# A change to a kernel

A Trainium2 kernel in raw Bass. Each change is traced through the code before it is run; then its result is given, and at the end why.

## The inputs

From the reference program:

~~~python
kernel_name = 'mk_early_fusion_embed_d1_tok_img768_r4_630dcc'
~~~

The reference program's inputs, by name, type and shape:

~~~text
x: float32 [16, 3, 128, 128]
x_txt: int32 [16, 128]
L0_tok_ln_weight: float32 [3840]
L0_tok_ln_bias: float32 [3840]
L0_tok_proj_weight: float32 [192, 3840]
L0_tok_proj_bias: float32 [192]
L0_txt_wte: float32 [50257, 192]
L0_txt_W_proj: float32 [512, 192]
L0_txt_ln_w: float32 [192]
L0_txt_ln_b: float32 [192]
L0_txt_W_val: float32 [512, 192]
L0_txt_W_out: float32 [192, 512]
L0_txt_trace0: float32 [8, 64, 64]
L0_attn_qkv_w: float32 [576, 192]
L0_attn_proj_w: float32 [192, 192]
L0_attn_proj_b: float32 [192]
L0_attn_rand_matrix: float32 [12, 16, 32]
L0_ffn_weight_t: int8 [192, 192]
L0_ffn_bias: float32 [192]
~~~

## The kernel

This version passes the check below. Parts that the changes do not touch are left out, as marked.

~~~python
from contextlib import ExitStack
import concourse.bass as bass
from concourse import mybir
ALU = mybir.AluOpType
ACT = mybir.ActivationFunctionType
AX = mybir.AxisListType
F32 = mybir.dt.float32
BF16 = mybir.dt.bfloat16
I32 = mybir.dt.int32
I8 = mybir.dt.int8
B, CH, IMG = 16, 3, 128
PATCH = 16
NW = IMG // PATCH
WIN = PATCH + 2
ROWS = CH * WIN
PIX = ROWS * WIN
PCH = -(-PIX // 128)
PK = PATCH * PATCH * 5 * CH
SEQ = 128
SPB = 8
TT = SEQ // SPB
D = 192
DA, DB = 128, D - 128
NHT, DT = 8, 64
HT = NHT * DT
NH, DH, M = 12, 16, 32
G = 3
HG = NH // G
GD, GM = HG * DH, HG * M
GO = GD + HG
NP = NW * NW
KB = PK // 8
ZB = PATCH // 2 * CH * WIN
TOK = NP + SEQ
PAIRS = B // 2
PT = 2 * TOK
EPS = 1e-5
ATT_EPS = 1e-12
ACT_SCALE = 0.02
EFF_SCALE = 0.02 * 0.01
LR, DECAY = 0.1, 0.99
MAGIC = 1.5 * 2.0 ** 23
def early_fusion_embed(nc, x, x_txt, ln_weight, ln_bias, proj_weight, proj_bias, wte, W_proj, ln_w, ln_b,
                       W_val, W_out, trace0, qkv_w, att_proj_w, att_proj_b, rand_matrix, ffn_w, ffn_b, out):
    with ExitStack() as ctx:
        def sb(name, shape, dt=F32):
            return ctx.enter_context(nc.sbuf_tensor(name, shape, dt))
        def sem(name):
            return ctx.enter_context(nc.semaphore(name))
        bank = [ctx.enter_context(nc.psum_tensor(f"bank{i}", [128, 512], F32)) for i in range(8)]
        ident = sb("ident", [128, 128])
        identb = sb("identb", [128, 128], BF16)
        ones = sb("ones", [128, 128])
        half = sb("half", [128, 16])
# ... lines 55 to 61 left out
        wvoT_a, wvoT_b = sb("wvoT_a", [DA, 2 * D]), sb("wvoT_b", [DB + 1, 2 * D])
        headmask = sb("headmask", [128, GD])
        rnd = sb("rnd", [128, G, M])
        bdq, bdk = sb("bdq", [128, G, GM]), sb("bdk", [128, G, GM])
        ffn8_a, ffn8_b = sb("ffn8_a", [DA, D // 4], I32), sb("ffn8_b", [DB, D // 4], I32)
        ffnw_a, ffnw_b = sb("ffnw_a", [DA, D], BF16), sb("ffnw_b", [DB + 1, D], BF16)
        fbias = sb("fbias", [128, D])
# ... lines 69 to 73 left out
        rows = sb("rows", [128, (TT + 2) * D + TT * (D + 1)])
        tok = rows[:, 0:(TT + 2) * D].rearrange("p (t d) -> p t d", d=D)
        xh = rows[:, (TT + 2) * D:(TT + 2) * D + TT * (D + 1)].rearrange("p (t d) -> p t d", d=D + 1)
        H = rows[:, 0:PAIRS * 3 * D].rearrange("p (t d) -> p t d", d=D)
# ... lines 78 to 94 left out
        mult = sb("mult", [128, PIX])
# ... lines 96 to 122 left out
        xn = cut(128, 3 * D).rearrange("p (t d) -> p t d", t=3)
        xT_a, xT_b = cut(DA, PT), cut(DB + 1, PT)
        Sq = cut(128, G * PT).rearrange("p (g n) -> p g n", g=G)
        Sk = cut(128, G * PT).rearrange("p (g n) -> p g n", g=G)
        qf = cut(128, G * PT).rearrange("p (g n) -> p g n", g=G)
        kf = cut(128, 3 * G * GM).rearrange("p (t n) -> p t n", t=3)
        vt = cut(128, 2 * G * (GD + 1)).rearrange("p (i g n) -> p i g n", i=2, g=G)
        vp = cut(128, 2 * G * (GD + 1)).rearrange("p (g i n) -> p g i n", g=G, i=2)
        kvm = cut(128, 2 * G * GO).rearrange("p (g i n) -> p g i n", g=G, i=2)
        rden = cut(128, 3 * NH).rearrange("p (t g h) -> p t g h", t=3, g=G)
        orow = cut(128, 3 * D).rearrange("p (t d) -> p t d", t=3)
        oT_a, oT_b = cut(DA, PT), cut(DB + 1, PT)
        xn2 = cut(128, 3 * D)
        hb = cut(128, 3 * D).rearrange("p (t d) -> p t d", t=3)
        st1, mv1 = cut(128, 18).rearrange("p (t s) -> p t s", t=3), cut(128, 6).rearrange("p (t s) -> p t s", t=3)
        st2, mv2 = cut(128, 18).rearrange("p (t s) -> p t s", t=3), cut(128, 6).rearrange("p (t s) -> p t s", t=3)
        ve1, rs1, ve2, rs2 = cut(128, 3), cut(128, 3), cut(128, 3), cut(128, 3)
        assert at[0] <= 14400 - NW * D
        q8 = sb("q8", [128, 3 * D + 1], BF16)
        qT_a, qT_b = sb("qT_a", [DA, PT], BF16), sb("qT_b", [DB + 1, PT], BF16)
# ... lines 143 to 159 left out
        ts_ready, tr_ready, xh_ready = sem("ts_ready"), sem("tr_ready"), sem("xh_ready")
        xh_set, xhT_zeroed = sem("xh_set"), sem("xhT_zeroed")
        tt_mm, tt_evac, c_mm, cs_ready = sem("tt_mm"), sem("tt_evac"), sem("c_mm"), sem("cs_ready")
        chain_mm, chain_ready = sem("chain_mm"), sem("chain_ready")
        xc_ready, xsq_ready, pv_ready, pr_ready = sem("xc_ready"), sem("xsq_ready"), sem("pv_ready"), sem("pr_ready")
        px_mm, px_evac, pm_mm, hp_ready, cbc_ready = (
            sem("px_mm"), sem("px_evac"), sem("pm_mm"), sem("hp_ready"), sem("cbc_ready"))
        cbc_mm = sem("cbc_mm")
        passed = sem("passed")
        xc_padded = sem("xc_padded")
        regrouped = [sem(f"regrouped{p}") for p in range(PAIRS)]
        tx_mm, tx_evac = sem("tx_mm"), sem("tx_evac")
        const_ready = sem("const_ready")
        ln1_stats, ln1_mv, ln1_ve, ln1_rstd, xn_ready = (
            sem("ln1_stats"), sem("ln1_mv"), sem("ln1_ve"), sem("ln1_rstd"), sem("xn_ready"))
        ln2_stats, ln2_mv, ln2_ve, ln2_rstd = sem("ln2_stats"), sem("ln2_mv"), sem("ln2_ve"), sem("ln2_rstd")
        xn2_ready, xr_ready, q8_ready, hb_ready = sem("xn2_ready"), sem("xr_ready"), sem("q8_ready"), sem("hb_ready")
        xT_mm, b6_evac, b7_evac = sem("xT_mm"), sem("b6_evac"), sem("b7_evac")
        qk_mm, k_copied, k_squared, q_split = sem("qk_mm"), sem("k_copied"), sem("k_squared"), sem("q_split")
        lg_mm, exp_done = sem("lg_mm"), sem("exp_done")
        v_mm, kv_mm, kvm_ready = sem("v_mm"), sem("kv_mm"), sem("kvm_ready")
        out_mm, rden_ready, o_ready, oT_mm = sem("out_mm"), sem("rden_ready"), sem("o_ready"), sem("oT_mm")
# ... lines 182 to 187 stand in the diff
        junk3 = junk[:].rearrange("p (r s) -> p r s", s=WIN)
        RINGS = [(0.0, 0, 0), (1.0, 1, 0), (1.0, 0, 1), (3.0, 1, 1), (4.0, 2, 1), (4.0, 1, 2), (5.0, 2, 2)]
        SHIFT = [(0, 0), (0, -1), (0, 1), (-1, 0), (1, 0)]
        def window(t4, dy, dx, rows=PATCH):
            return t4[:, :, 1 + dy:1 + dy + rows, 1 + dx:1 + dx + PATCH]
        def rows_of(col, t):
            lo = (SEQ, 0, 2 * SEQ)[t]
            return col[:, lo:lo + 128]
        def batches():
            yield "wqk", [(wqk[:, g, 0:DA], g * 128) for g in range(G)], wqkT_a[:, :]
            yield "wqk", [(wqk[:, g, DA:D], g * 128) for g in range(G)], wqkT_b[0:DB, :]
# ... lines 199 to 210 left out
        EARLY = list(batches())
# ... lines 212 to 215 left out
                  wfT[:, :, DA:D]) for k, lo in ((0, ZB), (1, 0))]
        LATE_BANK = (1, 4, 2, 3)
        TEXT_AT = {3: (0, 1), 7: tuple(range(2, PAIRS - 1))}
        def steps(eng, step):
            step(0, (True, False, False))
# ... lines 221 to 248 stand in the diff
            def load(dst, src, name):
                sp.dma_start(dst, src).then_inc(ld[name], 16)
            def row(t):
                return t.rearrange("(a k) -> a k", a=1)
            def load_pw(k):
                sl = slice(k * PK // 4, (k + 1) * PK // 4)
                sp.dma_start(pw_a[:, sl], proj_weight[0:DA, sl]).then_inc(ldpwa[k], 16)
            load(idx[:, 0:TT], x_txt.rearrange("b (s t) -> (b s) t", t=TT), "idx")
            load(norm[:, 0, :], ln_weight.rearrange("(p k) -> p k", p=128), "norm")
            sp.wait_ge(idx_zeroed, 1)
# ... lines 259 to 281 left out
            sp.wait_ge(xp_zeroed, 4)
# ... lines 283 to 294 left out
            load(fbias[:, :], row(ffn_b).broadcast_to([128, D]), "fbias")
            load(wvoT_b[DB:DB + 1, D:2 * D], row(att_proj_b), "aob")
            for b in range(B):
                if b == 0:
                    sp.wait_ge(hp_ready, NW)
                lo = (b % 2) * NP
                sp.dma_start(H[lo:lo + NP, 3 * (b // 2), :],
                             HP[b::B, :, :]).then_inc(regrouped[b // 2], 16)
# ... lines 303 to 320 stand in the diff
            for k in range(2):
                act.dma_start(wqk[k * GD:(k + 1) * GD, :, :],
                              qkv_w[k * D:(k + 1) * D, :].rearrange("(g p) d -> p g d", p=GD)).then_inc(ld["wqk"], 16)
            norm_rows(act, 1)
            for n, (what, src, dst) in enumerate(EARLY):
                act.wait_ge(wt_mm, n + 1)
                parts, cols = dst.shape
                if what == "tr0":
                    nc.scalar.mul(dst, bank[n % 2][0:parts, 0:cols], DECAY).then_inc(wt_evac, 1)
                else:
                    nc.scalar.copy(dst, bank[n % 2][0:parts, 0:cols]).then_inc(wt_evac, 1)
# ... lines 332 to 380 left out
            def step(s, on):
                def key_features(*tiles):
                    for t in tiles:
                        act.wait_ge(lg_mm, 6 * s - 6 + t + 1)
                        nc.scalar.activation(kf[:, t, :], bank[2 + t % 2][:, 0:G * GM], ACT.Exp).then_inc(exp_done, 1)
                def query_features(*groups):
                    for g in groups:
                        act.wait_ge(lg_mm, 6 * s - 6 + 3 + g + 1)
                        nc.scalar.activation(qf[:, g, :], bank[2 + (3 + g) % 2][:, 0:PT],
                                             ACT.Exp).then_inc(exp_done, 1)
# ... lines 391 to 409 left out
                if on[0]:
                    for g in range(G + 1):
                        if g < G:
# ... lines 413 to 415 left out
                            nc.scalar.copy(Sq[0:GD, g, :], z[0:GD, 0:PT]).then_inc(q_split, 1)
                        if g > 0:
                            act.wait_ge(k_copied, 3 * s + g)
                            nc.scalar.activation(Sk[0:GD, g - 1, :], Sk[GD:128, g - 1, :],
                                                 ACT.Square).then_inc(k_squared, 1)
                    act.wait_ge(v_mm, s + 1)
                    for i in range(2):
                        nc.scalar.copy(vp[i * NP:(i + 1) * NP, :, i, 0:GD],
                                       bank[0][i * NP:(i + 1) * NP, 0:D].rearrange("p (g n) -> p g n", g=G))
                    nc.scalar.copy(vt[:, 0, :, 0:GD], bank[0][:, D:2 * D].rearrange("p (g n) -> p g n", g=G))
                    nc.scalar.copy(vt[:, 1, :, 0:GD],
                                   bank[1][:, 0:D].rearrange("p (g n) -> p g n", g=G)).then_inc(rows_freed, 1)
# ... lines 428 to 439 stand in the diff
            def link(ins):
                chain[0] += 1
                ins.then_inc(pool_done, 1)
                pool.wait_ge(pool_done, chain[0])
            nc.gpsimd.memset(idx[:, TT:TT + 2], 0).then_inc(idx_zeroed, 1)
# ... lines 445 to 460 left out
            nc.gpsimd.memset(half[:, :], -0.5).then_inc(half_ready, 1)
# ... lines 462 to 466 left out
            for g in range(TT // 4):
                pool.wait_ge(ts_ready, 4 * g + 4)
                sl = slice(4 * g, 4 * g + 4)
# ... lines 470 to 487 left out
            for w in range(NW):
                pool.wait_ge(pv_ready, w + 1)
                link(nc.gpsimd.tensor_scalar(pve[:, w:w + 1], pvar[:, w:w + 1], EPS, None, ALU.add))
                nc.gpsimd.tensor_tensor(prs[:, w:w + 1], pve[:, w:w + 1], half[:, 0:1], ALU.pow).then_inc(pr_ready, 1)
            pool.wait_ge(ld["fbias"], 16)
            fb3 = fbias[:, :].rearrange("p (a d) -> p a d", a=1).broadcast_to([128, 3, D])
            def step(s, on):
                if on[0]:
                    wait_apart(pool, ln1_mv, s + 1)
                    nc.gpsimd.tensor_scalar(ve1, mv1[:, :, 1], EPS, None, ALU.add).then_inc(ln1_ve, 1)
                    pool.wait_ge(ln1_ve, s + 1)
                    nc.gpsimd.tensor_tensor(rs1, ve1, half[:, 0:3], ALU.pow).then_inc(ln1_rstd, 1)
                if on[2]:
                    wait_apart(pool, ln2_mv, s - 1)
                    nc.gpsimd.tensor_scalar(ve2, mv2[:, :, 1], EPS, None, ALU.add).then_inc(ln2_ve, 1)
                    pool.wait_ge(ln2_ve, s - 1)
# ... lines 504 to 509 stand in the diff
            def link(ins):
                chain[0] += 1
                ins.then_inc(dve_done, 1)
                dve.wait_ge(dve_done, chain[0])
            nc.vector.memset(xp[:, :, 0:1], 0.0).then_inc(xp_zeroed, 1)
# ... lines 515 to 679 left out
            nc.vector.tensor_tensor(wfT[:, :, DA:D], wfT[:, :, DA:D],
                                    bank[LATE_BANK[3]][:, :].rearrange("p (j d) -> p j d", d=DB),
                                    ALU.add).then_inc(wfT_ready, 1)
# ... lines 683 to 693 left out
                    attention_constants()
            patch_out(NW - 1)
            nc.vector.memset(vt[:, :, :, GD:GD + 1], 1.0)
            link(nc.vector.memset(vp[:, :, :, :], 0.0))
            for i in range(2):
# ... lines 699 to 704 stand in the diff
                        dve.wait_ge(regrouped[s], 32)
                    wait_apart(dve, tx_evac, s + 1)
                    Hs = H[:, bass.ds(3 * s, 3), :]
                    for t in range(3):
                        nc.vector.bn_stats(st1[:, t, :], Hs[:, t, :]).then_inc(ln1_stats, 1)
                    wait_apart(dve, ln1_stats, 3 * s + 3)
                    for t in range(3):
                        ins = nc.vector.bn_aggr(mv1[:, t, :], st1[:, t, :])
                    ins.then_inc(ln1_mv, 1)
                if on[0]:
                    dve.wait_ge(ln1_rstd, s + 1)
                    for t in range(3):
                        ins = nc.vector.tensor_scalar(xn[:, t, :], Hs[:, t, :], mv1[:, t, 0:1], rs1[:, t:t + 1],
                                                      ALU.subtract, ALU.mult)
                    ins.then_inc(xn_ready, 1)
                if on[2]:
# ... lines 721 to 737 stand in the diff
                    wait_apart(dve, rows_freed, freed(s, on, "proj"))
                    for t in range(3):
                        nc.vector.bn_stats(st2[:, t, :], Hp[:, t, :]).then_inc(ln2_stats, 1)
                if on[2]:
                    wait_apart(dve, ln2_stats, 3 * s - 3)
                    for t in range(3):
                        ins = nc.vector.bn_aggr(mv2[:, t, :], st2[:, t, :])
                    ins.then_inc(ln2_mv, 1)
                if on[0]:
                    for g in range(G):
                        dve.wait_ge(qk_mm, 3 * s + g + 1)
                        z = bank[4 + g % 2]
                        nc.vector.tensor_copy(Sk[GD:128, g, :], z[GD:128, 0:PT]).then_inc(k_copied, 1)
                def quantise():
                    dve.wait_ge(ln2_rstd, s - 1)
                    for t in range(3):
                        ins = nc.vector.tensor_scalar(xn2[:, t * D:(t + 1) * D], Hp[:, t, :], mv2[:, t, 0:1],
                                                      rs2[:, t:t + 1], ALU.subtract, ALU.mult)
                    ins.then_inc(xn2_ready, 1)
                    dve.wait_ge(xn2_ready, s - 1)
                    nc.vector.tensor_scalar(xn2, xn2, 1.0 / ACT_SCALE, MAGIC, ALU.mult, ALU.add).then_inc(xr_ready, 1)
                    dve.wait_ge(xr_ready, 2 * s - 3)
# ... lines 760 to 788 stand in the diff
                    for i in range(2):
                        own = slice(i * NP, (i + 1) * NP)
                        ins = nc.vector.reciprocal(rden[own, 0], patches[own, :, i, GD:GO])
                    ins.then_inc(rden_ready, 1)
                    dve.wait_ge(rden_ready, 2 * s - 1)
                    for t in (1, 2):
                        over_sum(orow[:, t, :], 128, rden[:, t], texts[:, t - 1])
                    dve.wait_ge(rden_ready, 2 * s)
                    for i in range(2):
# ... lines 798 to 813 stand in the diff
                                                   scalar=EFF_SCALE, in1=hb[:, 0:2, :], op0=ALU.mult, op1=ALU.add)
                    nc.vector.scalar_tensor_tensor(out=Hp[:, 2, :], in0=bank[1][:, 0:D], scalar=EFF_SCALE,
                                                   in1=hb[:, 2, :], op0=ALU.mult, op1=ALU.add).then_inc(rows_freed, 1)
                if on == (True, True, False):
# ... lines 818 to 823 stand in the diff
                n = src.shape[0]
                return nc.tensor.transpose(dst, src, idt[lo:lo + n, lo:lo + n])
            def spread(n):
                if n >= 3:
                    pe.wait_ge(bc_read, n - 2 if n < 6 else n)
# ... lines 829 to 835 left out
            def early(n):
                what, src, dst = EARLY[n]
# ... lines 838 to 906 left out
            def accumulate(dst, pairs):
                for n, (a, b) in enumerate(pairs):
                    ins = nc.tensor.matmul(dst, a, b, start=(n == 0), stop=(n == len(pairs) - 1))
                return ins
# ... lines 911 to 915 left out
            def chain_b():
# ... lines 917 to 919 left out
                for j in range(4):
                    sl = slice(j * 128, (j + 1) * 128)
# ... lines 922 to 971 left out
            pe.wait_ge(ffnw_ready, 1)
            pe.wait_ge(hp_ready, NW)
            pe.wait_ge(px_evac, 2 * NW)
            def turn_rows(what, dst_sem):
                for k, (lo, hi) in enumerate(((0, DA), (DA, D))):
# ... lines 977 to 982 stand in the diff
                def key_logits(*tiles):
# ... lines 984 to 997 stand in the diff
                    key_logits(0, 1)
                if on[2]:
                    pe.wait_ge(o_ready, s - 1)
                    pe.wait_ge(kvm_ready, s - 1)
                    pe.wait_ge(b7_evac, freed(s, on, "proj") - 1)
                    turn_rows(orow, oT_mm)
                if on[1]:
                    key_logits(2)
                    query_logits(0)
                if on[2]:
                    pe.wait_ge(b6_evac, freed6(s, on, "proj"))
# ... lines 1009 to 1018 stand in the diff
                        pe.wait_ge(b6_evac, freed6(s, on, "v") - 1)
                        pe.wait_ge(b7_evac, freed(s, on, "v") - 1)
                    turn_rows(xn, xT_mm)
                    if first:
                        text_rows(PAIRS - 1)
                if on[1]:
                    query_logits(1, 2)
                if on[0]:
                    pe.wait_ge(b6_evac, freed6(s, on, "v"))
                    pe.wait_ge(b7_evac, freed(s, on, "v"))
                    for g in range(G):
                        if g == 2:
                            pe.wait_ge(k_copied, 3 * s + 1)
                            pe.wait_ge(q_split, 3 * s + 1)
                        sl = slice(g * 128, (g + 1) * 128)
                        accumulate(bank[4 + g % 2][:, 0:PT],
                                   [(wqkT_a[:, sl], xT_a), (wqkT_b[:, sl], xT_b)]).then_inc(qk_mm, 1)
                if on[1]:
# ... lines 1037 to 1050 stand in the diff
                    else:
                        pe.wait_ge(rows_freed, freed(s, on, "v") - 1)
                    for t in range(3):
# ... lines 1054 to 1107 stand in the diff
_OUT = ((B, TOK, D), "float32")
def kernel(**inputs):
    import numpy as _np
    import concourse.bacc as _bacc
    from concourse import mybir as _mybir
# ... lines 1113 to 1126 left out
~~~

## The check

Each version is built for the chip and then run in the instruction-level simulator with its race detector on. The run must end, and the outputs must be finite and agree with the reference within bounds. A version can fail by a data race, a semaphore race, a deadlock, NaN or inf, wrong values, a read of memory that it has not written, or a refusal by the build. The simulator fills memory that was never written with NaN and refuses most reads of bytes that still belong to an earlier tile.

## Change 1, to the kernel above

~~~diff
--- before.py
+++ after.py
@@ -182,6 +182,9 @@
         proj_mm, rows_freed, ct_mm, ffn_mm, stored = (
             sem("proj_mm"), sem("rows_freed"), sem("ct_mm"), sem("ffn_mm"), sem("stored"))
         tile_summed, tile_final = sem("tile_summed"), sem("tile_final")
+        qT_ready, tail_xn2, tail_xr, tail_q8, tail_hb = (
+            sem("qT_ready"), sem("tail_xn2"), sem("tail_xr"), sem("tail_q8"), sem("tail_hb"))
+        tail_qa, tail_qb, tail_padded = sem("tail_qa"), sem("tail_qb"), sem("tail_padded")
         xp4 = xp[:].rearrange("p (r c) s -> p c r s", c=CH)
         mult4 = mult[:].rearrange("p (r c s) -> p c r s", c=CH, r=WIN)
         mult3 = mult[:].rearrange("p (r s) -> p r s", s=WIN)
@@ -221,28 +224,28 @@
             step(1, (True, True, False))
             with eng.Fori(2, PAIRS, 1) as s:
                 step(s, (True, True, True))
-            step(PAIRS, (False, True, True))
-            step(PAIRS + 1, (False, False, True))
+        LAST, AHEAD = PAIRS - 1, PAIRS - 2
+        tail_bank = [bank[0], bank[1], bank[2]]
+        tail_q = Sq[:, 0, 0:3 * (D + 2) // 2].bitcast(BF16).rearrange("p (t d) -> p t d", t=3)
+        tail_rows = [bank[4][:, 0:D], bank[4][:, D:2 * D], bank[5][:, 0:D]]
         def wait_apart(eng, semaphore, count):
             eng.wait_ge(semaphore, count)
             eng.sem_inc(passed, 1)
         def freed(s, on, what):
             if not on[2]:
                 return s + 1
-            before = 3 * s - 4 if on[1] else 3 * s - 5
-            order = ["proj", "v", "ffn"] if on[0] else ["proj", "ffn"]
-            return before + order.index(what) + 1
+            return 3 * s - 4 + ["proj", "v", "ffn"].index(what) + 1
         def freed6(s, on, what):
             if not on[2]:
                 return s + 1
-            return (2 * s - 2 if on[1] else 2 * s - 3) + ("proj", "v").index(what) + 1
+            return 2 * s - 2 + ("proj", "v").index(what) + 1
         def rows_bank(n):
             return 2 + 2 * (n % 3) if n < 6 else 6
         def norm_rows(eng, q):
             eng.wait_ge(norm3_ready, q + 1)
             eng.dma_start(nrow[q:6:3, :], norm3[:, q, :, :].rearrange("p v k -> p (v k)")).then_inc(ld["nrow"], 16)
-        def tile_rows(on, t):
-            return bank[t // 2][:, (t % 2) * D:(t % 2 + 1) * D] if on[1] else bank[t][:, 0:D]
+        def tile_rows(t):
+            return bank[t // 2][:, (t % 2) * D:(t % 2 + 1) * D]
         block = ctx.enter_context(nc.Block())
         @block.sync
         def _(sp):
@@ -303,18 +306,21 @@
             def step(s, on):
                 if on[2]:
                     p = s - 2
-                    if on[1]:
-                        sp.wait_ge(rows_freed, freed(s, on, "ffn"))
-                    else:
-                        sp.wait_ge(tile_final, 1)
+                    sp.wait_ge(rows_freed, freed(s, on, "ffn"))
                     sp.dma_start(out[bass.ds(2 * p, 2), 0:NP, :],
                                  H[:, bass.ds(3 * p, 1), :].rearrange("p t d -> p (t d)")).then_inc(stored, 16)
-                    if not on[1]:
-                        sp.wait_ge(tile_final, 3)
                     sp.dma_start(out[bass.ds(2 * p, 2), NP:TOK, :].rearrange("b n d -> n b d"),
                                  H[:, bass.ds(3 * p + 1, 2), :]).then_inc(stored, 16)
             steps(sp, step)
-            sp.wait_ge(stored, 32 * PAIRS)
+            sp.wait_ge(tile_final, 2)
+            sp.dma_start(out[2 * AHEAD:2 * AHEAD + 2, 0:NP, :], H[:, 3 * AHEAD, :]).then_inc(stored, 16)
+            sp.dma_start(out[2 * AHEAD:2 * AHEAD + 2, NP:TOK, :].rearrange("b n d -> n b d"),
+                         H[:, 3 * AHEAD + 1:3 * AHEAD + 3, :]).then_inc(stored, 16)
+            sp.wait_ge(tile_final, 3)
+            sp.dma_start(out[2 * LAST:2 * LAST + 2, 0:NP, :], H[:, 3 * LAST, :]).then_inc(stored, 16)
+            sp.wait_ge(tile_final, 5)
+            sp.dma_start(out[2 * LAST + 1, NP:TOK, :], H[:, 3 * LAST + 2, :]).then_inc(stored, 16)
+            sp.wait_ge(stored, 32 * PAIRS + 16)
         @block.scalar
         def _(act):
             act.dma_start(norm[:, 1, :], ln_bias.rearrange("(p k) -> p k", p=128)).then_inc(ld["norm"], 16)
@@ -428,12 +434,37 @@
                 if on[2]:
                     act.wait_ge(ct_mm, s - 2 + 1)
                     b7 = bank[7][:, :].bitcast(BF16)
-                    if on[1]:
-                        nc.scalar.copy(qT_a[:, :], b7[:, 0:PT])
-                        nc.scalar.copy(qT_b[0:DB, :], b7[0:DB, PT:2 * PT]).then_inc(b7_evac, 1)
-                    else:
-                        nc.scalar.copy(qT_a[:, :], b7[:, 0:PT]).then_inc(b7_evac, 1)
+                    nc.scalar.copy(qT_a[:, :], b7[:, 0:PT])
+                    nc.scalar.copy(qT_b[0:DB, :], b7[0:DB, PT:2 * PT]).then_inc(b7_evac, 1)
             steps(act, step)
+            def attended(p):
+                act.wait_ge(oT_mm, 2 * p + 1)
+                nc.scalar.copy(oT_a, bank[6][:, 0:PT]).then_inc(b6_evac, 1)
+                act.wait_ge(oT_mm, 2 * p + 2)
+                nc.scalar.copy(oT_b[0:DB, :], bank[7][0:DB, 0:PT]).then_inc(b7_evac, 1)
+            def key_features(t):
+                act.wait_ge(lg_mm, 6 * LAST + t + 1)
+                nc.scalar.activation(kf[:, t, :], bank[2 + t % 2][:, 0:G * GM], ACT.Exp).then_inc(exp_done, 1)
+            def query_features(g):
+                act.wait_ge(lg_mm, 6 * LAST + 3 + g + 1)
+                nc.scalar.activation(qf[:, g, :], bank[2 + (3 + g) % 2][:, 0:PT], ACT.Exp).then_inc(exp_done, 1)
+            key_features(0)
+            key_features(1)
+            attended(AHEAD)
+            key_features(2)
+            for g in range(G):
+                query_features(g)
+            attended(LAST)
+            act.wait_ge(ct_mm, AHEAD + 1)
+            b3 = bank[3][:, :].bitcast(BF16)
+            nc.scalar.copy(qT_a[:, :], b3[:, 0:PT])
+            nc.scalar.copy(qT_b[0:DB, :], b3[0:DB, PT:2 * PT]).then_inc(qT_ready, 1)
+            for t in range(3):
+                act.wait_ge(ct_mm, LAST + 1 + t)
+                nc.scalar.copy(qT_a[:, t * 128:(t + 1) * 128],
+                               bank[7][:, :].bitcast(BF16)[:, t * 128:(t + 1) * 128]).then_inc(tail_qa, 1)
+            act.wait_ge(tile_final, 4)
+            act.dma_start(out[2 * LAST, NP:TOK, :], H[:, 3 * LAST + 1, :]).then_inc(stored, 16)
         @block.gpsimd
         def _(pool):
             chain = [0]
@@ -504,6 +535,18 @@
                     nc.gpsimd.tensor_tensor(rs2, ve2, half[:, 0:3], ALU.pow).then_inc(ln2_rstd, 1)
                     nc.gpsimd.tensor_tensor(hb, H[:, bass.ds(3 * (s - 2), 3), :], fb3, ALU.add).then_inc(hb_ready, 1)
             steps(pool, step)
+            def scale_rows(p):
+                pool.wait_ge(ln2_mv, p + 1)
+                nc.gpsimd.tensor_scalar(ve2, mv2[:, :, 1], EPS, None, ALU.add).then_inc(ln2_ve, 1)
+                pool.wait_ge(ln2_ve, p + 1)
+                nc.gpsimd.tensor_tensor(rs2, ve2, half[:, 0:3], ALU.pow).then_inc(ln2_rstd, 1)
+            scale_rows(AHEAD)
+            pool.wait_ge(xn2_ready, AHEAD + 1)
+            nc.gpsimd.tensor_tensor(hb, H[:, 3 * AHEAD:3 * AHEAD + 3, :], fb3, ALU.add).then_inc(hb_ready, 1)
+            for t in range(3):
+                pool.wait_ge(tile_summed, t + 1)
+                nc.gpsimd.tensor_tensor(xn[:, t, :], H[:, 3 * LAST + t, :], fbias[:, :], ALU.add).then_inc(tail_hb, 1)
+            scale_rows(LAST)
         @block.vector
         def _(dve):
             chain = [0]
@@ -699,6 +742,22 @@
                 nc.vector.memset(vp[i * NP:(i + 1) * NP, :, i, GD:GD + 1], 1.0)
             nc.vector.memset(xT_b[DB:DB + 1, :], 1.0)
             nc.vector.memset(oT_b[DB:DB + 1, :], 1.0).then_inc(const_ready, 1)
+            def mask_products(s):
+                dve.wait_ge(kv_mm, s)
+                kv = bank[6][:, 0:2 * G * (GD + 1)].rearrange("p (a n) -> p a n", a=2 * G)
+                km = kvm.rearrange("p g i n -> p (g i) n")
+                nc.vector.tensor_tensor(km[:, :, 0:GD], kv[:, :, 0:GD],
+                                        headmask[:, :].unsqueeze(1).broadcast_to([128, 2 * G, GD]), ALU.mult)
+                nc.vector.tensor_tensor(km[:, :, GD:GO], kv[:, :, GD:GD + 1].broadcast_to([128, 2 * G, HG]),
+                                        headmask[:, ::DH].unsqueeze(1).broadcast_to([128, 2 * G, HG]),
+                                        ALU.mult).then_inc(kvm_ready, 1)
+            def over_sum(dst, parts, sums, rows):
+                return nc.vector.scalar_tensor_tensor(
+                    out=dst.rearrange("p (g h d) -> p g h d", g=G, h=HG),
+                    in0=sums.unsqueeze(3).broadcast_to([parts, G, HG, DH]), scalar=1.0 / (ATT_EPS * M),
+                    in1=rows[:, :, 0:GD].rearrange("p g (h d) -> p g h d", h=HG), op0=ALU.min, op1=ALU.mult)
+            texts = bank[5][:, 0:2 * G * GO].rearrange("p (t g n) -> p t g n", t=2, g=G)
+            patches = bank[4][:, 0:2 * G * GO].rearrange("p (g i n) -> p g i n", g=G, i=2)
             def step(s, on):
                 if on[0]:
                     if not on[2]:
@@ -721,17 +780,7 @@
                     p = s - 2
                     Hp = H[:, bass.ds(3 * p, 3), :]
                     rows01 = bank[0][:, 0:2 * D].rearrange("p (t d) -> p t d", t=2)
-                if on[2] and not on[1]:
-                    for t in range(3):
-                        dve.wait_ge(proj_mm, s - 1 + t)
-                        ins = nc.vector.tensor_tensor(Hp[:, t, :], bank[t][:, 0:D], Hp[:, t, :], ALU.add)
-                        ins.then_inc(tile_summed, 1)
-                        if t > 0:
-                            dve.wait_ge(tile_summed, t)
-                            nc.vector.bn_stats(st2[:, t - 1, :], Hp[:, t - 1, :]).then_inc(ln2_stats, 1)
-                    dve.wait_ge(tile_summed, 3)
-                    nc.vector.bn_stats(st2[:, 2, :], Hp[:, 2, :]).then_inc(ln2_stats, 1)
-                elif on[2]:
+                if on[2]:
                     dve.wait_ge(proj_mm, s - 1)
                     nc.vector.tensor_tensor(Hp[:, 0:2, :], rows01, Hp[:, 0:2, :], ALU.add)
                     nc.vector.tensor_tensor(Hp[:, 2, :], bank[1][:, 0:D], Hp[:, 2, :], ALU.add).then_inc(rows_freed, 1)
@@ -760,29 +809,10 @@
                     nc.vector.tensor_scalar(xn2, xn2, MAGIC + 127.0, MAGIC - 128.0, ALU.min, ALU.max).then_inc(xr_ready, 1)
                     dve.wait_ge(xr_ready, 2 * s - 2)
                     nc.vector.tensor_scalar(q8[:, 0:3 * D], xn2, MAGIC, None, ALU.subtract).then_inc(q8_ready, 1)
-                def mask_products():
-                    dve.wait_ge(kv_mm, s)
-                    kv = bank[6][:, 0:2 * G * (GD + 1)].rearrange("p (a n) -> p a n", a=2 * G)
-                    km = kvm.rearrange("p g i n -> p (g i) n")
-                    nc.vector.tensor_tensor(km[:, :, 0:GD], kv[:, :, 0:GD],
-                                            headmask[:, :].unsqueeze(1).broadcast_to([128, 2 * G, GD]), ALU.mult)
-                    nc.vector.tensor_tensor(km[:, :, GD:GO], kv[:, :, GD:GD + 1].broadcast_to([128, 2 * G, HG]),
-                                            headmask[:, ::DH].unsqueeze(1).broadcast_to([128, 2 * G, HG]),
-                                            ALU.mult).then_inc(kvm_ready, 1)
-                if on[2] and on[0]:
+                if on[2]:
                     quantise()
                 if on[1]:
-                    mask_products()
-                if on[2] and not on[0]:
-                    quantise()
-                if on[1]:
-                    def over_sum(dst, parts, sums, rows):
-                        return nc.vector.scalar_tensor_tensor(
-                            out=dst.rearrange("p (g h d) -> p g h d", g=G, h=HG),
-                            in0=sums.unsqueeze(3).broadcast_to([parts, G, HG, DH]), scalar=1.0 / (ATT_EPS * M),
-                            in1=rows[:, :, 0:GD].rearrange("p g (h d) -> p g h d", h=HG), op0=ALU.min, op1=ALU.mult)
-                    texts = bank[5][:, 0:2 * G * GO].rearrange("p (t g n) -> p t g n", t=2, g=G)
-                    patches = bank[4][:, 0:2 * G * GO].rearrange("p (g i n) -> p g i n", g=G, i=2)
+                    mask_products(s)
                     dve.wait_ge(out_mm, 2 * s - 1)
                     nc.vector.reciprocal(rden[:, 1:3], texts[:, :, :, GD:GO]).then_inc(rden_ready, 1)
                     dve.wait_ge(out_mm, 2 * s)
@@ -798,16 +828,7 @@
                         own = slice(i * NP, (i + 1) * NP)
                         ins = over_sum(orow[own, 0, :], NP, rden[own, 0], patches[own, :, i])
                     ins.then_inc(o_ready, 1)
-                if on[2] and not on[1]:
-                    dve.wait_ge(ct_mm, s - 1)
-                    nc.vector.tensor_copy(qT_b[0:DB, :], bank[6][0:DB, :].bitcast(BF16)[:, 0:PT]).then_inc(b7_evac, 1)
-                    dve.wait_ge(hb_ready, s - 1)
-                    for t in range(3):
-                        dve.wait_ge(ffn_mm, s - 1 + t)
-                        nc.vector.scalar_tensor_tensor(
-                            out=Hp[:, t, :], in0=bank[t][:, 0:D], scalar=EFF_SCALE,
-                            in1=hb[:, t, :], op0=ALU.mult, op1=ALU.add).then_inc(tile_final, 1)
-                elif on[2]:
+                if on[2]:
                     dve.wait_ge(ffn_mm, s - 1)
                     dve.wait_ge(hb_ready, s - 1)
                     nc.vector.scalar_tensor_tensor(out=Hp[:, 0:2, :], in0=rows01,
@@ -818,6 +839,89 @@
                     for p in range(2, PAIRS):
                         dve.wait_ge(regrouped[p], 32)
             steps(dve, step)
+            HA, HL = H[:, 3 * AHEAD:3 * AHEAD + 3, :], H[:, 3 * LAST:3 * LAST + 3, :]
+            dve.wait_ge(proj_mm, AHEAD + 1)
+            nc.vector.tensor_tensor(HA[:, 0:2, :], bank[0][:, 0:2 * D].rearrange("p (t d) -> p t d", t=2),
+                                    HA[:, 0:2, :], ALU.add)
+            nc.vector.tensor_tensor(HA[:, 2, :], bank[1][:, 0:D], HA[:, 2, :], ALU.add).then_inc(rows_freed, 1)
+            dve.wait_ge(rows_freed, 3 * AHEAD + 3)
+            for t in range(3):
+                nc.vector.bn_stats(st2[:, t, :], HA[:, t, :]).then_inc(ln2_stats, 1)
+            dve.wait_ge(ln2_stats, 3 * AHEAD + 3)
+            for t in range(3):
+                ins = nc.vector.bn_aggr(mv2[:, t, :], st2[:, t, :])
+            ins.then_inc(ln2_mv, 1)
+            mask_products(PAIRS)
+            dve.wait_ge(ln2_rstd, AHEAD + 1)
+            for t in range(3):
+                ins = nc.vector.tensor_scalar(xn2[:, t * D:(t + 1) * D], HA[:, t, :], mv2[:, t, 0:1],
+                                              rs2[:, t:t + 1], ALU.subtract, ALU.mult)
+            ins.then_inc(xn2_ready, 1)
+            dve.wait_ge(out_mm, 2 * PAIRS - 1)
+            nc.vector.reciprocal(rden[:, 1:3], texts[:, :, :, GD:GO]).then_inc(rden_ready, 1)
+            nc.vector.memset(tail_q[:, :, D:D + 1], 0.0).then_inc(tail_padded, 1)
+            dve.wait_ge(rden_ready, 2 * PAIRS - 1)
+            for t in (1, 2):
+                over_sum(orow[:, t, :], 128, rden[:, t], texts[:, t - 1])
+            dve.wait_ge(out_mm, 2 * PAIRS)
+            for i in range(2):
+                own = slice(i * NP, (i + 1) * NP)
+                ins = nc.vector.reciprocal(rden[own, 0], patches[own, :, i, GD:GO])
+            ins.then_inc(rden_ready, 1)
+            dve.wait_ge(rden_ready, 2 * PAIRS)
+            for i in range(2):
+                own = slice(i * NP, (i + 1) * NP)
+                ins = over_sum(orow[own, 0, :], NP, rden[own, 0], patches[own, :, i])
+            ins.then_inc(o_ready, 1)
+            dve.wait_ge(xn2_ready, AHEAD + 1)
+            nc.vector.tensor_scalar(xn2, xn2, 1.0 / ACT_SCALE, MAGIC, ALU.mult, ALU.add).then_inc(xr_ready, 1)
+            dve.wait_ge(xr_ready, 2 * AHEAD + 1)
+            nc.vector.tensor_scalar(xn2, xn2, MAGIC + 127.0, MAGIC - 128.0, ALU.min, ALU.max).then_inc(xr_ready, 1)
+            dve.wait_ge(xr_ready, 2 * AHEAD + 2)
+            nc.vector.tensor_scalar(q8[:, 0:3 * D], xn2, MAGIC, None, ALU.subtract).then_inc(q8_ready, 1)
+            for t in range(3):
+                dve.wait_ge(proj_mm, LAST + 1 + t)
+                nc.vector.tensor_tensor(HL[:, t, :], tail_bank[t][:, 0:D], HL[:, t, :], ALU.add).then_inc(tile_summed, 1)
+                if t > 0:
+                    dve.wait_ge(tile_summed, t)
+                    nc.vector.bn_stats(st2[:, t - 1, :], HL[:, t - 1, :]).then_inc(ln2_stats, 1)
+            dve.wait_ge(tile_summed, 3)
+            nc.vector.bn_stats(st2[:, 2, :], HL[:, 2, :]).then_inc(ln2_stats, 1)
+            dve.wait_ge(ln2_stats, 3 * LAST + 3)
+            for t in range(3):
+                ins = nc.vector.bn_aggr(mv2[:, t, :], st2[:, t, :])
+            ins.then_inc(ln2_mv, 1)
+            dve.wait_ge(ffn_mm, AHEAD + 1)
+            dve.wait_ge(hb_ready, AHEAD + 1)
+            nc.vector.scalar_tensor_tensor(out=HA[:, 0:2, :], in0=bank[4][:, 0:2 * D].rearrange("p (t d) -> p t d", t=2),
+                                           scalar=EFF_SCALE, in1=hb[:, 0:2, :], op0=ALU.mult,
+                                           op1=ALU.add).then_inc(tile_final, 1)
+            nc.vector.scalar_tensor_tensor(out=HA[:, 2, :], in0=bank[5][:, 0:D], scalar=EFF_SCALE, in1=hb[:, 2, :],
+                                           op0=ALU.mult, op1=ALU.add).then_inc(tile_final, 1)
+            dve.wait_ge(ln2_rstd, LAST + 1)
+            dve.wait_ge(q8_ready, AHEAD + 1)
+            for t in range(3):
+                sl = slice(t * D, (t + 1) * D)
+                nc.vector.tensor_scalar(xn2[:, sl], HL[:, t, :], mv2[:, t, 0:1], rs2[:, t:t + 1],
+                                        ALU.subtract, ALU.mult).then_inc(tail_xn2, 1)
+                dve.wait_ge(tail_xn2, t + 1)
+                nc.vector.tensor_scalar(xn2[:, sl], xn2[:, sl], 1.0 / ACT_SCALE, MAGIC,
+                                        ALU.mult, ALU.add).then_inc(tail_xr, 1)
+                dve.wait_ge(tail_xr, 2 * t + 1)
+                nc.vector.tensor_scalar(xn2[:, sl], xn2[:, sl], MAGIC + 127.0, MAGIC - 128.0,
+                                        ALU.min, ALU.max).then_inc(tail_xr, 1)
+                dve.wait_ge(tail_xr, 2 * t + 2)
+                nc.vector.tensor_scalar(tail_q[:, t, 0:D], xn2[:, sl], MAGIC, None, ALU.subtract).then_inc(tail_q8, 1)
+            for t in range(3):
+                dve.wait_ge(ct_mm, LAST + 1 + t)
+                nc.vector.tensor_copy(qT_b[0:DB, t * 128:(t + 1) * 128],
+                                      bank[6][0:DB, :].bitcast(BF16)[:, t * 128:(t + 1) * 128]).then_inc(tail_qb, 1)
+            for t in range(3):
+                dve.wait_ge(tail_hb, t + 1)
+                dve.wait_ge(ffn_mm, LAST + 1 + t)
+                nc.vector.scalar_tensor_tensor(
+                    out=HL[:, t, :], in0=tail_bank[t][:, 0:D], scalar=EFF_SCALE,
+                    in1=xn[:, t, :], op0=ALU.mult, op1=ALU.add).then_inc(tile_final, 1)
         @block.tensor
         def _(pe):
             def turn(dst, src, lo=0, idt=ident):
@@ -977,6 +1081,40 @@
                     for t in range(3):
                         ins = turn(rows_of(bank[6 + k][0:hi - lo, :], t), what[:, t, lo:hi])
                     ins.then_inc(dst_sem, 1)
+            def key_tile(t):
+                for g in range(G):
+                    ins = accumulate(bank[2 + t % 2][:, g * GM:(g + 1) * GM], [(rows_of(Sk[:, g, :], t), bdk[:, g, :])])
+                ins.then_inc(lg_mm, 1)
+            def query_group(g):
+                accumulate(bank[2 + (3 + g) % 2][:, 0:PT], [(bdq[:, g, :], Sq[:, g, :])]).then_inc(lg_mm, 1)
+            def weigh_values():
+                for g in range(G):
+                    f, c = slice(g * GM, (g + 1) * GM), 2 * g * (GD + 1)
+                    nc.tensor.matmul(bank[6][:, c:c + 2 * (GD + 1)], kf[:, 0, f],
+                                     vp[:, g].rearrange("p i n -> p (i n)"), start=True, stop=False)
+                    for i in range(2):
+                        ins = nc.tensor.matmul(bank[6][:, c + i * (GD + 1):c + (i + 1) * (GD + 1)],
+                                               kf[:, 1 + i, f], vt[:, i, g, :], start=False, stop=(i == 1))
+                ins.then_inc(kv_mm, 1)
+            def attend_texts():
+                for t in (1, 2):
+                    for g in range(G):
+                        ins = accumulate(bank[5][:, ((t - 1) * G + g) * GO:((t - 1) * G + g + 1) * GO],
+                                         [(rows_of(qf[:, g, :], t), kvm[:, g, t - 1, :])])
+                ins.then_inc(out_mm, 1)
+            def attend_patches():
+                for g in range(G):
+                    ins = accumulate(bank[4][:, 2 * g * GO:2 * (g + 1) * GO],
+                                     [(rows_of(qf[:, g, :], 0), kvm[:, g].rearrange("p i n -> p (i n)"))])
+                ins.then_inc(out_mm, 1)
+            def proj_tile(t, to):
+                return accumulate(to, [(rows_of(oT_a, t), wvoT_a[:, D:2 * D]), (rows_of(oT_b, t), wvoT_b[:, D:2 * D])])
+            def quantised_tile(t, row, dims_a, dims_b):
+                turn(dims_a[:, t * 128:(t + 1) * 128], row[:, 0:DA], idt=identb)
+                return turn(dims_b[0:DB + 1, t * 128:(t + 1) * 128], row[:, DA:D + 1], idt=identb)
+            def ffn_tile(t, to):
+                sl = slice(t * 128, (t + 1) * 128)
+                return accumulate(to, [(qT_a[:, sl], ffnw_a[:, :]), (qT_b[:, sl], ffnw_b[:, :])])
             def step(s, on):
                 first = on == (True, False, False)
                 second = on == (True, True, False)
@@ -984,14 +1122,11 @@
                     for t in tiles:
                         if not (second and t < 2):
                             pe.wait_ge(exp_done, 6 * s - 6 + t - 1)
-                        for g in range(G):
-                            ins = accumulate(bank[2 + t % 2][:, g * GM:(g + 1) * GM],
-                                             [(rows_of(Sk[:, g, :], t), bdk[:, g, :])])
-                        ins.then_inc(lg_mm, 1)
+                        key_tile(t)
                 def query_logits(*groups):
                     for g in groups:
                         pe.wait_ge(exp_done, 6 * s - 6 + 3 + g - 1)
-                        accumulate(bank[2 + (3 + g) % 2][:, 0:PT], [(bdq[:, g, :], Sq[:, g, :])]).then_inc(lg_mm, 1)
+                        query_group(g)
                 if on[1]:
                     pe.wait_ge(k_squared, 3 * s)
                     pe.wait_ge(q_split, 3 * s)
@@ -1009,10 +1144,8 @@
                     pe.wait_ge(b7_evac, freed(s, on, "proj"))
                     pe.wait_ge(rows_freed, freed(s, on, "proj") - 1)
                     for t in range(3):
-                        ins = accumulate(tile_rows(on, t),
-                                         [(rows_of(oT_a, t), wvoT_a[:, D:2 * D]), (rows_of(oT_b, t), wvoT_b[:, D:2 * D])])
-                        if t == 2 or not on[1]:
-                            ins.then_inc(proj_mm, 1)
+                        ins = proj_tile(t, tile_rows(t))
+                    ins.then_inc(proj_mm, 1)
                 if on[0]:
                     pe.wait_ge(xn_ready, s + 1)
                     if not first:
@@ -1037,14 +1170,7 @@
                     if second:
                         pe.wait_ge(rows_freed, 1)
                     pe.wait_ge(exp_done, 6 * s - 6 + 3)
-                    for g in range(G):
-                        f, c = slice(g * GM, (g + 1) * GM), 2 * g * (GD + 1)
-                        nc.tensor.matmul(bank[6][:, c:c + 2 * (GD + 1)], kf[:, 0, f],
-                                         vp[:, g].rearrange("p i n -> p (i n)"), start=True, stop=False)
-                        for i in range(2):
-                            ins = nc.tensor.matmul(bank[6][:, c + i * (GD + 1):c + (i + 1) * (GD + 1)],
-                                                   kf[:, 1 + i, f], vt[:, i, g, :], start=False, stop=(i == 1))
-                    ins.then_inc(kv_mm, 1)
+                    weigh_values()
                 if on[0]:
                     if first:
                         pe.wait_ge(tx_evac, PAIRS)
@@ -1054,54 +1180,85 @@
                         ins = accumulate(bank[t // 2][:, (t % 2) * D:(t % 2 + 1) * D],
                                          [(rows_of(xT_a, t), wvoT_a[:, 0:D]), (rows_of(xT_b, t), wvoT_b[:, 0:D])])
                     ins.then_inc(v_mm, 1)
-                def quantised_rows():
+                if on[2]:
                     pe.wait_ge(q8_ready, s - 1)
                     pe.wait_ge(b7_evac, freed(s, on, "ffn") - 1)
-                    if not on[1]:
-                        pe.wait_ge(b6_evac, freed6(s, on, "proj"))
                     b7 = bank[7][:, :].bitcast(BF16)
-                    dims_b = b7[0:DB + 1, PT:2 * PT] if on[1] else bank[6][0:DB + 1, :].bitcast(BF16)[:, 0:PT]
                     for t in range(3):
-                        turn(b7[:, t * 128:(t + 1) * 128], q8[:, t * D:t * D + DA], idt=identb)
-                        ins = turn(dims_b[:, t * 128:(t + 1) * 128], q8[:, t * D + DA:(t + 1) * D + 1], idt=identb)
+                        ins = quantised_tile(t, q8[:, t * D:(t + 1) * D + 1], b7, b7[:, PT:2 * PT])
                     ins.then_inc(ct_mm, 1)
-                def attend():
+                if on[1]:
                     pe.wait_ge(kvm_ready, s)
                     pe.wait_ge(exp_done, 6 * s)
                     if on[0]:
                         pe.wait_ge(k_copied, 3 * s + 2)
                         pe.wait_ge(q_split, 3 * s + 2)
-                    for t in (1, 2):
-                        for g in range(G):
-                            ins = accumulate(bank[5][:, ((t - 1) * G + g) * GO:((t - 1) * G + g + 1) * GO],
-                                             [(rows_of(qf[:, g, :], t), kvm[:, g, t - 1, :])])
-                    ins.then_inc(out_mm, 1)
+                    attend_texts()
                     if on[0]:
                         pe.wait_ge(k_copied, 3 * s + 3)
                         pe.wait_ge(q_split, 3 * s + 3)
-                    for g in range(G):
-                        ins = accumulate(bank[4][:, 2 * g * GO:2 * (g + 1) * GO],
-                                         [(rows_of(qf[:, g, :], 0), kvm[:, g].rearrange("p i n -> p (i n)"))])
-                    ins.then_inc(out_mm, 1)
-                if on[2] and on[0]:
-                    quantised_rows()
-                if on[1]:
-                    attend()
-                if on[2] and not on[0]:
-                    quantised_rows()
+                    attend_patches()
                 if on[2]:
-                    pe.wait_ge(b7_evac, freed(s, on, "ffn") + (not on[1]))
-                    if on[1]:
-                        pe.wait_ge(rows_freed, freed(s, on, "ffn") - 1)
-                    else:
-                        pe.wait_ge(tile_summed, 3)
+                    pe.wait_ge(b7_evac, freed(s, on, "ffn"))
+                    pe.wait_ge(rows_freed, freed(s, on, "ffn") - 1)
                     for t in range(3):
-                        sl = slice(t * 128, (t + 1) * 128)
-                        ins = accumulate(tile_rows(on, t),
-                                         [(qT_a[:, sl], ffnw_a[:, :]), (qT_b[:, sl], ffnw_b[:, :])])
-                        if t == 2 or not on[1]:
-                            ins.then_inc(ffn_mm, 1)
+                        ins = ffn_tile(t, tile_rows(t))
+                    ins.then_inc(ffn_mm, 1)
             steps(pe, step)
+            pe.wait_ge(k_squared, 3 * PAIRS)
+            pe.wait_ge(q_split, 3 * PAIRS)
+            for t in range(2):
+                pe.wait_ge(exp_done, 6 * LAST + t - 1)
+                key_tile(t)
+            pe.wait_ge(o_ready, AHEAD + 1)
+            pe.wait_ge(kvm_ready, AHEAD + 1)
+            pe.wait_ge(b7_evac, PAIRS + 2 * AHEAD)
+            turn_rows(orow, oT_mm)
+            pe.wait_ge(exp_done, 6 * LAST + 1)
+            key_tile(2)
+            pe.wait_ge(exp_done, 6 * LAST + 2)
+            query_group(0)
+            pe.wait_ge(b6_evac, PAIRS + AHEAD + 1)
+            pe.wait_ge(b7_evac, PAIRS + 2 * AHEAD + 1)
+            pe.wait_ge(rows_freed, PAIRS + 2 * AHEAD)
+            for t in range(3):
+                ins = proj_tile(t, tile_rows(t))
+            ins.then_inc(proj_mm, 1)
+            for g in (1, 2):
+                pe.wait_ge(exp_done, 6 * LAST + 3 + g - 1)
+                query_group(g)
+            pe.wait_ge(exp_done, 6 * LAST + 3)
+            weigh_values()
+            pe.wait_ge(kvm_ready, PAIRS)
+            pe.wait_ge(exp_done, 6 * PAIRS)
+            attend_texts()
+            attend_patches()
+            pe.wait_ge(o_ready, PAIRS)
+            turn_rows(orow, oT_mm)
+            pe.wait_ge(q8_ready, AHEAD + 1)
+            b3 = bank[3][:, :].bitcast(BF16)
+            for t in range(3):
+                ins = quantised_tile(t, q8[:, t * D:(t + 1) * D + 1], b3, b3[:, PT:2 * PT])
+            ins.then_inc(ct_mm, 1)
+            pe.wait_ge(b6_evac, PAIRS + LAST + 1)
+            pe.wait_ge(b7_evac, PAIRS + 2 * AHEAD + 2)
+            pe.wait_ge(rows_freed, PAIRS + 2 * AHEAD + 1)
+            for t in range(3):
+                proj_tile(t, tail_bank[t][:, 0:D]).then_inc(proj_mm, 1)
+            pe.wait_ge(qT_ready, 1)
+            for t in range(3):
+                ins = ffn_tile(t, tail_rows[t])
+            ins.then_inc(ffn_mm, 1)
+            pe.wait_ge(tail_padded, 1)
+            for t in range(3):
+                pe.wait_ge(tail_q8, t + 1)
+                quantised_tile(t, tail_q[:, t, 0:D + 1], bank[7][:, :].bitcast(BF16),
+                               bank[6][:, :].bitcast(BF16)).then_inc(ct_mm, 1)
+            pe.wait_ge(tile_summed, 3)
+            for t in range(3):
+                pe.wait_ge(tail_qa, t + 1)
+                pe.wait_ge(tail_qb, t + 1)
+                ffn_tile(t, tail_bank[t][:, 0:D]).then_inc(ffn_mm, 1)
 _INS = ["x", "x_txt", "L0_tok_ln_weight", "L0_tok_ln_bias", "L0_tok_proj_weight", "L0_tok_proj_bias", "L0_txt_wte",
         "L0_txt_W_proj", "L0_txt_ln_w", "L0_txt_ln_b", "L0_txt_W_val", "L0_txt_W_out", "L0_txt_trace0",
         "L0_attn_qkv_w", "L0_attn_proj_w", "L0_attn_proj_b", "L0_attn_rand_matrix", "L0_ffn_weight_t", "L0_ffn_bias"]
~~~

### Trace

1. Hunks in order.
- New semaphores: `qT_ready`, `tail_xn2`, `tail_xr`, `tail_q8`, `tail_hb`, `tail_qa`, `tail_qb`, `tail_padded`.
- `steps` loses its last two steps. `tail_q` aliases `Sq`; `tail_bank` is banks 0, 1, 2; `tail_rows` is banks 4 and 5. `freed`, `freed6` and `tile_rows` lose their drain branches.
- SP: five tail waits and stores, with `stored` total 32 * PAIRS + 16.
- ACT: tail `attended`, key and query features, `qT` copies from bank 3 and then bank 7, and one store.
- Pool: `scale_rows`, `hb`, and `xn` reused for biased rows.
- DVE: `mask_products` and `over_sum` are hoisted; a long written-out tail reads banks 0-2, 4, 5 and 6.
- PE: helpers, then a written-out tail using banks 0-7.

2. Do the evacuation counts agree? PAIRS = 8, LAST = 7, AHEAD = 6. In step 7, `freed` gives 18, 19, 20 for proj, v, ffn, and `freed6` gives 13, 14. The tail starts with `b7_evac` 20, `b6_evac` 14 and `rows_freed` 20. PE waits for 20 on bank 7 before turning AHEAD's `orow`. It then waits for `b6_evac` 15, `b7_evac` 21 and `rows_freed` 20. ACT's `attended(AHEAD)` supplies 15 and 21. DVE's add makes `rows_freed` 21, and its wait is 3 * 6 + 3 = 21. The second pass waits for 16, 22 and 21; `attended(LAST)` supplies 16 and 22. The counts close.

3. Remaining counters. `proj_mm`, `ct_mm` and `ffn_mm` stand at 6 after the loop, reach 7 for AHEAD, and then 8, 9, 10 for LAST, as `LAST + 1 + t` asks. `exp_done` stands at 42. The key tiles wait for 41, 42, 43 and the query groups for 44, 45, 46, each being the previous reader of bank 2 or 3. `xr_ready` waits are 13 and 14, and `rden_ready` waits are 15 and 16. `tile_final` gets 2 from AHEAD and reaches 5 with LAST. `stored` is 12 + 2 + 3 = 17 DMAs, or 272 = 32 * 8 + 16. No count is left unmet.

4. Can the tail deadlock? PE's AHEAD ffn waits for `qT_ready`, which ACT gives after `attended(LAST)` and `ct_mm` 7, both issued earlier by PE. DVE waits for `ffn_mm` 7 before LAST's quantisation, and PE's `tail_q8` waits come after that ffn. Pool's `hb` needs `xn2_ready` 7, which does not depend on `hb`. The chain advances.

5. Reused SBUF. `tail_q` covers 291 of the 384 floats of `Sq[:, 0]`, giving 582 bf16 as three rows of 194. Its pad memset follows `out_mm` 15, which PE raises after all query groups have read `Sq`; columns 0 to 191 are written later, before `tail_q8`. The pad column has its own writer and `tail_padded`. `xn` was last read by PE in step 7; Pool overwrites it after `tile_summed`, which follows a later PE increment. `hb` is rewritten after `xn2_ready` 7, which DVE raises after its last read of the old rows. `mv2` is rewritten by DVE after `ln2_rstd` 7, hence after Pool's read. `qT_a` and `qT_b` are rewritten for LAST after `ct_mm` 8, which PE issues after AHEAD's ffn. These accesses are ordered.

6. Bank reuse between phases. Bank 3 takes AHEAD's transposes after `exp_done` 48. Banks 4 and 5 take AHEAD's ffn after `o_ready` 8, past DVE's reads. Banks 0 and 1 take LAST's proj after `rows_freed` 21. Bank 2 was last read by query group 1's Exp, covered by 48. LAST's proj and ffn use one bank per tile, and the ffn waits for `tile_summed` 3. Each of these handovers has its wait.

7. Transposes of LAST: does a wait separate the tiles within a bank? PE runs, for t = 0, 1, 2: `pe.wait_ge(tail_q8, t + 1)`, then `quantised_tile(t, ..., bank[7]..., bank[6]...).then_inc(ct_mm, 1)`. All three tiles go into bank 7 at bf16 columns t * 128 and into bank 6 at the same columns. ACT's reader is released by `ct_mm` 8 + t and copies columns t * 128 of bank 7. After tile 0, PE writes tile 1 into bank 7 once `tail_q8` is 2; it never waits for `tail_qa` there, since those waits come only in the later ffn loop. Tile 1's write and ACT's read of tile 0 are thus unordered in one bank, though their bytes differ.

8. Could DVE's program order save the bank 6 side? DVE issues all of the `tail_q` writes, the third of which raises `tail_q8` to 3, and then waits for `ct_mm` 8 and reads tile 0 from `bank[6][0:DB, :]`. `ct_mm` 8 may long have been met. The same increment to 3 releases PE to write tile 2 into bank 6, on partitions 0 to 64. DVE's read of tile 0 on partitions 0 to 63 therefore starts at about the time PE writes tile 2. `ct_mm` 10 would mean that PE is finished, but DVE asks only for 8 for its first copy and 9 for its second. The overlap is not only possible but natural.

9. Is that a fault when the columns differ? The Trainium skill's PSUM page says that a TensorE write and a VectorE or ScalarE access to the same bank and 32-partition quadrant at once raise `PSUM_COLLISION`, disjoint columns included, and that guarding must be by bank and quadrant. Here quadrants 0 and 1 are shared in bank 6, and all four in bank 7. The removed drain code raised `ct_mm` once, after the third tile, so its readers started when both banks were finished; that protection went with the per-tile increment.

10. Weighing. Counts, aliases and handovers close. The unclosed place is LAST's per-tile transposes: ACT on bank 7 and DVE on bank 6 read earlier tiles while PE may write later ones, and DVE's first copy meets PE's third tile on the expected timing. The check counts bank conflicts among data races, and nothing earlier in the tail is seen to fail. The forecast is a data race in banks 6 and 7. The residual doubt is whether the detector flags disjoint columns.

Verdict before the run: it fails with a data race (chance of passing: 12 in 100).

### Result

The version failed with a data race.

~~~text
PsumBankConflict: PSUM bank conflict (core 0): PE WRITE(bank7) and the earlier Activation READ(bank7) both use PSUM bank 7, partitions 0-31, and nothing orders them: the earlier instruction is Activation instruction #289 and engine PE is only synchronized with Activation instructions through #288.
Prior Instruction I-512 : ACT TensorCopy wait:S[ct_mm]>=8 out=[dt.bfloat16@qT_a_set:[[384, 128], [1, 128]]] in=[dt.bfloat16@bank7_set:[[1024, 128], [1, 128]]]  update:S[tail_qa]++1
Current Instruction I-2184 :  PE Matmult wait:S[tail_q8]>=2 out=[dt.bfloat16@bank7_set+128:[[1024, 128], [1, 128]]] in=[dt.bfloat16@identb_set:[[128, 128], [1, 128]], dt.bfloat16@arena_set+2882:[[28800, 128], [1, 128]]] start_tensor_calc=True stop_tensor_calc=True is_transpose=True tile_size=(128, 128) tile_position=(0, 0) 
~~~

## Trying a fix

Step 7 found this: Activation #289 (I-512) reads bank 7 after `ct_mm` 8, while PE's I-2184 writes tile 1 at column 128 after `tail_q8` 2. PE is synchronized only through #288. Separate banks for each tile and reader also cure step 8's bank 6 side.

~~~diff
--- before.py
+++ after.py
@@ -227,4 +227,6 @@
         LAST, AHEAD = PAIRS - 1, PAIRS - 2
         tail_bank = [bank[0], bank[1], bank[2]]
+        turned_a = [bank[7], bank[3], bank[4]]
+        turned_b = [bank[6], bank[5], bank[2]]
         tail_q = Sq[:, 0, 0:3 * (D + 2) // 2].bitcast(BF16).rearrange("p (t d) -> p t d", t=3)
         tail_rows = [bank[4][:, 0:D], bank[4][:, D:2 * D], bank[5][:, 0:D]]
@@ -463,5 +465,5 @@
                 act.wait_ge(ct_mm, LAST + 1 + t)
                 nc.scalar.copy(qT_a[:, t * 128:(t + 1) * 128],
-                               bank[7][:, :].bitcast(BF16)[:, t * 128:(t + 1) * 128]).then_inc(tail_qa, 1)
+                               turned_a[t][:, :].bitcast(BF16)[:, t * 128:(t + 1) * 128]).then_inc(tail_qa, 1)
             act.wait_ge(tile_final, 4)
             act.dma_start(out[2 * LAST, NP:TOK, :], H[:, 3 * LAST + 1, :]).then_inc(stored, 16)
@@ -916,5 +918,5 @@
                 dve.wait_ge(ct_mm, LAST + 1 + t)
                 nc.vector.tensor_copy(qT_b[0:DB, t * 128:(t + 1) * 128],
-                                      bank[6][0:DB, :].bitcast(BF16)[:, t * 128:(t + 1) * 128]).then_inc(tail_qb, 1)
+                                      turned_b[t][0:DB, :].bitcast(BF16)[:, t * 128:(t + 1) * 128]).then_inc(tail_qb, 1)
             for t in range(3):
                 dve.wait_ge(tail_hb, t + 1)
@@ -1253,6 +1255,6 @@
             for t in range(3):
                 pe.wait_ge(tail_q8, t + 1)
-                quantised_tile(t, tail_q[:, t, 0:D + 1], bank[7][:, :].bitcast(BF16),
-                               bank[6][:, :].bitcast(BF16)).then_inc(ct_mm, 1)
+                quantised_tile(t, tail_q[:, t, 0:D + 1], turned_a[t][:, :].bitcast(BF16),
+                               turned_b[t][:, :].bitcast(BF16)).then_inc(ct_mm, 1)
             pe.wait_ge(tile_summed, 3)
             for t in range(3):
~~~

Six banks now separate the tiles and readers. Bank 3 is free after `qT_ready`; banks 2, 4 and 5 are free once `tail_q8` follows DVE's sums and AHEAD's final reads. Bank 2's ffn write waits for `tail_qb` 3. No count changes and no wait is added, so no new deadlock arises. The remaining risk is an ordering fault elsewhere in the long tail that the first message hid. Chance of passing: 86 in 100.

The patched version passed the check.

The pass confirms that the reported pair in bank 7 is gone and that the six handovers raise no conflict in the simulator; the patched version was not run on a chip. The patch cures the fault: no later tile of LAST's transposes enters a bank whose reader an earlier tile released. It gives up no printed overlap and keeps the increment per tile, but ties banks 2 to 5 to the transposes too. Bank 6's side was never tested alone.

## Why change 1 failed

The bytes are disjoint. The rule that decides is in the message and the PSUM page of the Trainium skill: accesses of two engines to one bank and quadrant must be ordered, whatever the columns. Before the change one `ct_mm` increment after the third tile supplied that order.

By that page, an overlap on a chip raises `PSUM_COLLISION` and colliding reads mostly return wrong data, so a run whose timing overlaps would be harmed (not run).

The trace in hindsight. Step 7 decided it. Step 8's bank 6 conflict has the same cause; DVE's first copy is unordered with PE's second tile as well as its third, since it waits only for `ct_mm` 8. That conflict exists in the code but was not the one reported; in the patched version DVE reads the second halves from banks 6, 5 and 2, one per tile. Recounted: `ct_mm` 8, 9, 10; `b7_evac` 20, 21, 22; `rows_freed` 20 and 21; `stored` 272. Step 1 miscounts SP's tail: the diff gives SP four stores and four waits there, and the fifth tail store is ACT's, as the sum in step 3 has it. The result settles the doubt in step 10: the detector flags disjoint columns of one bank. The step 2 starting counts rest partly on left-out lines.

To carry over. When one increment after a group of PE writes is split into one per tile, check that the reader released by each tile does not share a PSUM bank and quadrant with the writes of the tiles still to come, even in other columns, unless a wait orders those writes after the read.
